# A change to a kernel

A Trainium2 kernel in raw Bass. Each change is traced through the code before it is run; then its result is given, and at the end why.

## The inputs

From the reference program:

~~~python
kernel_name = 'mk_decoder_postln_d1_seqx_r2_754a04'
~~~

The reference program's inputs, by name, type and shape:

~~~text
x: float32 [4, 2048, 512]
ctx_1024: float32 [4, 154, 512]
fside_1x16xSxS2_0: float32 [1, 16, 2048, 154]
L0_attn_Wq: float32 [512, 512]
L0_attn_Wk: float32 [512, 512]
L0_attn_fc1_w: float32 [16, 1]
L0_attn_fc1_b: float32 [16]
L0_attn_fc2_w: float32 [512, 16]
L0_attn_fc2_b: float32 [512]
L0_xattn_w_out: float32 [512, 512]
L0_ffn_W_in: float32 [512, 2048]
L0_ffn_b_in: float32 [2048]
L0_ffn_W_out: float32 [2048, 512]
L0_ffn_b_out: float32 [512]
~~~

## The kernel

This version passes the check below. Parts that the changes do not touch are left out, as marked.

~~~python
import numpy as np
import concourse.bass as bass
from concourse import mybir
from collections import namedtuple
from contextlib import ExitStack
F32 = mybir.dt.float32
F16 = mybir.dt.float16
BF16 = mybir.dt.bfloat16
ALU = mybir.AluOpType
ACT = mybir.ActivationFunctionType
AX = mybir.AxisListType
RMAX = bass.bass_isa.ReduceOp.max
P = 128
BATCH, SEQ, DIM = 4, 2048, 512
KEYS = 154
HEADS = 16
# ... lines 17 to 20 left out
BLK = 512
# ... lines 22 to 30 left out
def self_attention_stage(nc, x_rows, x_cols, wq_cols, wk_cols, fc1_w, fc1_b, fc2_stack, fc2_select,
                         rope_cos, rope_sin, causal_bias, identity, key_stack, key_blocks, ks_dram, kb_dram, x1_rows, bias_rows, b_rows, rows_in,
                         block, sems):
    BLOCKS = SEQ // BLK
# ... lines 35 to 41 left out
    with ExitStack() as ctx:
        def sb(name, shape, dt):
            return ctx.enter_context(nc.sbuf_tensor(name, shape, dt))
        def sem(name):
            return sems.enter_context(nc.semaphore(name))
# ... lines 47 to 50 left out
        xc = sb("xc", [P, 2, KC, BLK], F32)
        x_hi = sb("x_hi", [P, 2, KC, BLK], F16)
        x_lo = sb("x_lo", [P, 2, KC, BLK], F16)
        raw = sb("raw", [P, 2, KC, BLK], BF16)
        rope_t = sb("rope_t", [P, 4, 2, BLK], BF16)
# ... lines 56 to 67 left out
        qT = sb("qT", [P, 2, KC, BLK], BF16)
# ... lines 69 to 73 left out
        hT = sb("hT", [FC2_ROWS, BLK], BF16)
# ... lines 75 to 82 left out
        kb_stage = sb("kb_stage", [P, 4 * KEYS], F32)
        ks16 = sb("ks16", [STACK, 4 * KPAD], F16)
        kb16 = sb("kb16", [P, 4 * KEYS], F16)
# ... lines 86 to 88 left out
        ps_proj = [ctx.enter_context(nc.psum_tensor(f"ps_proj{i}", [P, BLK], F32)) for i in range(2)]
# ... lines 90 to 157 left out
        def _(sp):
            sp.dma_start(w_stage[:, 0], wk_cols.rearrange("(c p) o -> p c o", p=P)).then_inc(weights_in[0], 16)
            sp.dma_start(xc[:, 0], x_cols[0, :, 0:BLK].rearrange("(c p) t -> p c t", p=P)).then_inc(xc_in[0], 16)
            sp.dma_start(w_stage[:, 1], wq_cols.rearrange("(c p) o -> p c o", p=P)).then_inc(weights_in[1], 16)
            sp.dma_start(xc[:, 1], x_cols[0, :, BLK:2 * BLK].rearrange("(c p) t -> p c t", p=P)).then_inc(xc_in[1], 16)
            def step(b, j):
                if inside(*at(b, j, 2)) and not (isinstance(b, int) and b < 0):
                    nb, nj = at(b, j, 2)
                    sp.wait_ge(x_lo_ready, b * BLOCKS + j + 1)
                    sp.dma_start(xc[:, nj % 2], x_cols[bass.ds(nb, 1), :, nj * BLK:(nj + 1) * BLK].rearrange(
# ... lines 168 to 177 left out
        def _(pool):
# ... lines 179 to 188 left out
            def root_and_store(b, j):
# ... lines 190 to 195 left out
                pool.dma_start(x1_rows[bass.ds(b, 1), j * BLK:(j + 1) * BLK, :].rearrange("b (t p) d -> p (b t) d", p=P),
                               x1[:, j % 2]).then_inc(x1_out[j % 2], 16)
            def load_keys(b, j):
# ... lines 199 to 202 left out
                pool.dma_start(kb_stage[:], key_blocks[bass.ds(b, 1), :, j * 4 * KEYS:(j + 1) * 4 * KEYS].rearrange(
                    "b r k -> r (b k)")).then_inc(keys_in, 16)
            def split_keys(b, j):
# ... lines 206 to 221 left out
                pool.dma_start(kb_dram[bass.ds(b, 1), :, j * 4 * KEYS:(j + 1) * 4 * KEYS].rearrange(
                    "b r k -> r (b k)"), kb16[:]).then_inc(kb_out, 16)
                load_keys(*at(b, j, 1))
            def load_rows(b, j):
                if isinstance(b, int) and b == BATCH - 1:
                    pool.dma_start(b_rows[:, j], bias_rows[:, j * P:(j + 1) * P, :].rearrange("h p k -> p h k")).then_inc(
# ... lines 228 to 240 left out
        def _(act):
# ... lines 242 to 262 left out
            def attn_relu(b, j):
# ... lines 264 to 269 left out
                act.activation(hT[:, :], ps_h16[0:FC2_ROWS, 0:BLK], ACT.Copy).then_inc(hT_ready, 1)
# ... lines 271 to 319 left out
        def _(dve):
# ... lines 321 to 340 left out
            def rope_parts(b, j, m):
# ... lines 342 to 344 left out
                cos_b, sin_b = (t[:, :, j * BLK:(j + 1) * BLK] for t in (cos_sb, sin_sb))
# ... lines 346 to 353 left out
            def rope_sums(b, j, m):
# ... lines 355 to 357 left out
                if m == 0:
                    dst = kT[:, :, j * BLK:(j + 1) * BLK]
# ... lines 360 to 492 left out
        def _(pe):
# ... lines 494 to 509 left out
            def scores(b, j, lo, hi):
# ... lines 511 to 514 left out
                for s, (i, k0, w) in [(s, piece) for s, piece in enumerate(PIECES) if piece[0] // 4 == j][lo:hi]:
                    if counts(b * NPIECE + s - 1):
                        pe.wait_ge(exp_done, b * NPIECE + s - 1)
                    for h in range(0, w, BLK):
                        wh = min(BLK, w - h)
# ... lines 520 to 570 left out
Lasting = namedtuple("Lasting", "ident_f ident_h amax_run b_in_sb amax1 w_scale col_scale ax_all x_scale b_rows bt_main")
CrossAttentionTail = namedtuple("CrossAttentionTail", "sp pool act dve pe quarters first biased lg_done mx_ready amax_part "
                                "x2_out last_maximum")
def cross_attention_stage(nc, x1_rows, ks_dram, kb_dram, v_main, v_tail, bias_rows, bias_main, bias_tail,
                          w_out, identity, x2_rows, rows_in, block, done, sems, shared):
    UNITS = BATCH * SEQ // BLK
    BLOCKS = SEQ // BLK
    SCALE = float(HD) ** -0.5
    WSCALE = 64.0
    with ExitStack() as ctx:
        def sb(name, shape, dt):
            return ctx.enter_context(nc.sbuf_tensor(name, shape, dt))
        def sem(name):
            return sems.enter_context(nc.semaphore(name))
        def pair(name):
            return [sem(f"{name}{i}") for i in range(2)]
        ident_f, ident_h, b_rows, bt_main = shared.ident_f, shared.ident_h, shared.b_rows, shared.bt_main
        qs = sb("qs", [P, 2, HEADS, BLK], F16)
        kb = sb("kb", [P, 2, HEADS * KEYS], F16)
# ... lines 590 to 599 left out
        bt_tail = sb("bt_tail", [P, GROUPS, BLK], F32)
        logit = sb("logit", [P, 4, BLK], F32)
        pT = sb("pT", [P, 2, 5, BLK], F32)
# ... lines 603 to 606 left out
        combT = sb("combT", [P, 2, 2, KC, BLK], F16)
# ... lines 608 to 620 left out
        ps_w = ctx.enter_context(nc.psum_tensor("ps_w", [P, 512], F32))
# ... lines 622 to 638 left out
        mx_done = sem("mx_done")
# ... lines 640 to 660 left out
        QUARTERS = 4 * UNITS
        TAIL = QUARTERS - 4
# ... lines 663 to 667 left out
        def over_quarters(lo, hi, quarter):
            for q in range(lo, hi):
                quarter(q // 4, q % 4, (q // 4) % 2)
        def over_spans(lo, hi, quarter):
            for q in range(lo, hi):
                quarter(q // 16, q // 4 % 4, q % 4)
# ... lines 674 to 682 left out
        def _(sp):
# ... lines 684 to 722 left out
            def load_bias(s, g):
                sp.dma_start(bt_main[:, g], bias_main[4 * g:4 * g + 4].rearrange("h k (s t) -> k h s t", t=BLK)[
                    :, :, bass.ds(s, 1), :].rearrange("k h s t -> k h (s t)")).then_inc(bt_in[g], 16)
                sp.dma_start(bt_tail[:, g], bias_tail[g].rearrange("k (s t) -> k s t", t=BLK)[
                    :, bass.ds(s, 1), :].rearrange("k s t -> k (s t)")).then_inc(bt_in[g], 16)
            def load_kb(b, e):
                sp.dma_start(kb[:, e], kb_dram[b]).then_inc(kb_in[e], 16)
# ... lines 730 to 745 left out
            def quarter(s, b, i):
                n = 4 * s + b
                if 4 * n + i == -7:
                    sp.wait_ge(ident_ready, 2)
                turn_heads(*span_at(s, b, i, 6))
                turn_stack(*span_at(s, b, i, 4))
                if 4 * n + i >= -5:
                    load_x1(*span_at(s, b, i, 7))
                if 4 * n + i == -3:
                    for j in range(2):
                        sp.wait_ge(done.x1_out[j], 16 * done.blocks // 2)
                    sp.wait_ge(done.ks_out, 16 * done.blocks)
                    sp.wait_ge(done.kb_out, 16 * done.blocks)
                    load_bias(0, 0)
                if 4 * n + i == -2:
                    load_v(0, 0)
                    load_bias(0, 1)
                    load_kb(1, 1)
                if n < 0:
                    return
                load_residual(*span_at(s, b, i, -6))
                if isinstance(s, int) and n == 0 and i < 2:
                    load_bias(0, 2 + i)
                if isinstance(s, int) and n == 0 and i == 2:
                    w_chunks = w_out.rearrange("(c p) n -> p c n", p=P)
                    sp.dma_start(y[:], w_chunks[:, 0:2]).then_inc(wo_in, 16)
                    sp.dma_start(x2t[:], w_chunks[:, 2:4]).then_inc(wo_in, 16)
                if isinstance(s, int) and n >= UNITS:
                    return
                if i == 0 and not (isinstance(s, int) and n >= UNITS - 2):
                    sp.wait_ge(mx_done, 32 * (n + 1))
                    load_kb((b + 2) % BATCH, b % 2)
                if i == 1 and not last(n):
                    if not first(n):
                        sp.wait_ge(pv_done, 8 * n)
                    load_ks((b + 1) % BATCH, (b + 1) % 2)
                    load_v((b + 1) % BATCH, (b + 1) % 2)
                if not (isinstance(s, int) and s == UNITS // BATCH - 1) and b == BATCH - 1 and i >= 1:
                    sp.wait_ge(biased, 5 * (4 * n + i))
                    load_bias(s + 1, i - 1)
                if not first(n) and b == 0 and i == 0:
                    sp.wait_ge(biased, 20 * n)
                    load_bias(s, GROUPS - 1)
            for q in range(-8, TAIL):
                quarter(q // 16, q // 4 % 4, q % 4)
            rest["sp"] = lambda q: quarter(q // 16, q // 4 % 4, q % 4)
        @block.gpsimd
        def _(pool):
            pool.wait_ge(done.rope_ready, 2 * done.blocks)
            pool.memset(minus_half[:], -0.5).then_inc(half_set, 1)
            def load_rows(s, t):
                pool.dma_start(b_rows[:, t], bias_rows.rearrange("h (s t p) k -> t p h s k", t=4, p=P)[
# ... lines 798 to 839 left out
            def quarter(s, b, i):
                n = 4 * s + b
                combined_low(*span_at(s, b, i, -2))
                reciprocal_root(*span_at(s, b, i, -7))
                finish(*span_at(s, b, i, -7))
                low_half(*span_at(s, b, i, 6))
                if isinstance(s, int) and not 0 <= n < 4 * (UNITS // BATCH - 1):
                    pass
                elif b == 2:
                    pool.wait_ge(mx_done, 8 * (4 * (n + 1) + i + 1))
                    load_rows(s + 1, i)
            over_spans(LEAD, -5, quarter)
            done.last["split_keys"]()
            over_spans(-5, -4, quarter)
            done.last["load_rows"]()
            done.last["root_and_store"]()
            over_spans(-4, TAIL, quarter)
            rest["pool"] = lambda q: quarter(q // 16, q // 4 % 4, q % 4)
        @block.scalar
        def _(act):
# ... lines 860 to 901 left out
            def quarter(n, i, e):
                copy_combined(*at(n, i, -3), (e + (i - 3) // 4) % 2)
                weights(n, i, 0)
                weights(n, i, 1)
                weights(n, i, 2)
                combined_high(*at(n, i, -2))
                weights(n, i, 3)
                stack_halves(*at(n, i, 6))
                weights(n, i, 4)
                token_half(*at(n, i, 7))
            over_quarters(LEAD, -5, quarter)
            done.last["exps"]()
            done.last["attn_relu"]()
            over_quarters(-5, -4, quarter)
            for t in range(4):
                done.last["squares"](t)
            over_quarters(-4, TAIL, quarter)
            rest["act"] = lambda q: quarter(q // 4, q % 4, (q // 4) % 2)
        @block.vector
        def _(dve):
            def maximum(nu, t, k):
# ... lines 923 to 928 left out
                dve.tensor_reduce(stack[:, t % 2, 2 * k:2 * k + 2, 3 * HD], ps_m[k % 2][:, 0:2 * KEYS].rearrange(
# ... lines 930 to 961 left out
            def residual(nu, t):
# ... lines 963 to 970 left out
                dve.scalar_tensor_tensor(out=y[:, s], in0=ps_w[:], scalar=1.0 / WSCALE, in1=xres[:, s],
# ... lines 972 to 982 left out
            dve.tensor_copy(ident_h[:], ident_f[:]).then_inc(ident_ready, 1)
# ... lines 984 to 1003 left out
            def quarter(n, i, e):
                if first(n) and i == 3:
                    split_w_out()
                for k in range(8):
                    maximum(*at(n, i, 5), k)
                    if k < 5:
                        add_bias(n, i, k)
                    if k == 1:
                        normalise(*at(n, i, -2), 1)
                    if k == 7:
                        residual(*at(n, i, -6))
                    if k == 5:
                        normalise(*at(n, i, -1), 0)
                    if k == 6:
                        magnitude(*at(n, i, -8))
# ... lines 1019 to 1022 left out
            over_quarters(LEAD, -4, quarter)
            done.last["residual"]()
            over_quarters(-4, -3, quarter)
            done.last["variance"]()
            done.last["normalise"]()
            over_quarters(-3, TAIL, quarter)
            rest["dve"] = lambda q: quarter(q // 4, q % 4, (q // 4) % 2)
            rest["last_maximum"] = last_maximum
        @block.tensor
        def _(pe):
            def max_pair(nu, t, eu, k):
# ... lines 1034 to 1038 left out
                    pe.wait_ge(kb_in[eu], 16 * (nu // 2 + 1))
                    pe.wait_ge(rows_in[t], 16 * (nu // 4 + 1))
                if not (isinstance(tile, int) and 8 * tile + k < 2):
                    pe.wait_ge(mx_ready, 8 * tile + k - 1)
                out = ps_m[k % 2][:, 0:2 * KEYS]
                pe.matmul(out, q_heads[:, t % 2, (k // 2) * P:(k // 2 + 1) * P],
                          kb[:, eu, 2 * k * KEYS:(2 * k + 2) * KEYS], start=True, stop=False)
                pe.matmul(out, ident_h[:], b_rows[:, t, 2 * k:2 * k + 2, :],
                          start=False, stop=True).then_inc(mx_done, 1)
            def logits(n, e, g, k):
                if not inside(n, g):
                    return
                at = 20 * n + 5 * g + k
                if first(n) and g == 0 and k == 0:
                    pe.wait_ge(done.exp_done, done.pieces)
                    pe.wait_ge(done.y_ready, 4 * done.blocks)
                    pe.wait_ge(done.hT_ready, done.blocks)
                if g == 0 and k == 0:
                    pe.wait_ge(st_in[0], 32 * (n + 1))
                    pe.wait_ge(st_in[1], 32 * (n + 1))
                    pe.wait_ge(ks_in[e], 32 * (n // 2 + 1))
                if not (isinstance(at, int) and at < 2):
                    pe.wait_ge(biased, at - 1)
                out = ps_l[(5 * g + k) % 2]
                if k == 0:
                    for j in range(4):
                        mm = pe.matmul(out[KTAIL * j:KTAIL * (j + 1), :], ks[:, e, 4 * g + j, P:KPAD],
                                       qs[0:STACK, e, 4 * g + j, :], start=True, stop=True)
                else:
                    mm = pe.matmul(out[:, :], ks[:, e, 4 * g + k - 1, 0:P], qs[0:STACK, e, 4 * g + k - 1, :],
                                   start=True, stop=True)
                mm.then_inc(lg_done, 1)
            def values(nu, g, eu, t, part):
                if not inside(nu, g):
                    return
                c = t // 2
                at = 2 * (4 * nu + g) + c
                if part == 0 and t % 2 == 0:
                    pe.wait_ge(exp_done, 5 * (4 * nu + g + 1))
                    pe.wait_ge(v_in[eu], 32 * (nu // 2 + 1))
                    if not (isinstance(at, int) and at < 2):
                        pe.wait_ge(comb_ready, at - 1)
                base = (t % 2) * 4 * VW
                tok = slice(t * P, (t + 1) * P)
                if part == 0:
                    pe.matmul(ps_o[c][:, base:base + 4 * VW], pT[:, g % 2, 0, tok], vt[:, eu, g, :],
                              start=(t % 2 == 0), stop=False, skip_group_check=True)
                else:
                    h = part - 1
                    mm = pe.matmul(ps_o[c][:, base + h * VW:base + (h + 1) * VW], pT[:, g % 2, part, tok],
                                   vm[:, eu, 4 * g + h, :], start=False, stop=(part == 4 and t % 2 == 1),
                                   skip_group_check=True)
                    if part == 4 and t % 2 == 1:
                        mm.then_inc(pv_done, 1)
            def transpose_combined(nu, g):
                if not inside(nu, g):
                    return
                pe.wait_ge(comb_split, 4 * nu + g + 1)
                if not first(4 * nu + g):
                    pe.wait_ge(ct_ready, 4 * nu + g)
                for a, half in enumerate((comb_hi, comb_lo)):
                    for t in range(4):
                        mm = pe.transpose(ps_t16[:, (4 * a + t) * P:(4 * a + t + 1) * P], half[:, t // 2, t % 2, :],
                                          ident_h[:])
                mm.then_inc(ct_done, 1)
            def project(nu, t, eu, c):
                if not inside(nu, t):
                    return
                tile = 4 * nu + t
                if c == 0:
                    pe.wait_ge(ct_ready, 4 * (nu + 1))
                    if first(tile):
                        pe.wait_ge(wo_ready, 4)
                    if not first(tile):
                        pe.wait_ge(y_ready, tile)
                for a, w in ((0, wo_hi), (1, wo_hi), (0, wo_lo)):
                    mm = pe.matmul(ps_w[:], combT[:, eu, a, c, t * P:(t + 1) * P], w[:, c, :],
                                   start=(c == 0 and a == 0 and w is wo_hi), stop=(c == KC - 1 and w is wo_lo))
                if c == KC - 1:
                    mm.then_inc(w_done, 1)
# ... lines 1119 to 1128 stand in the diff
                    for v in range(20 * k // 8, 20 * (k + 1) // 8):
                        values(*group, v // 5, v % 5)
                    if k == 0:
                        transpose_combined(*at(n, i, -3))
                    if k in PROJECT_AT:
                        project(*tile, PROJECT_AT.index(k))
            done.last["transpose_pre"]()
# ... lines 1136 to 1142 stand in the diff
def feed_forward_stage(nc, x2_rows, w_in_rows, b_in, w_out_rows, b_out, hidden, resid, out, block, sems, shared, tail):
    NBLK = BATCH * SEQ // BLK
    FC = FF // P
    FG = FC // 4
    ROUND = 1.5 * 2.0 ** 23
    A_MAX, W_MAX, TINY = 32767.0, 127.0, 1e-8
    x2_blocks = x2_rows.rearrange("b (n t p) d -> (b n) p t d", t=4, p=P)
    out_blocks = out.rearrange("b (n t p) d -> (b n) p t d", t=4, p=P)
    with ExitStack() as outer:
        def keep(name, shape, dt):
            return outer.enter_context(nc.sbuf_tensor(name, shape, dt, side="right"))
        w2 = keep("w2", [P, FC, DIM], F16)
        row_scale = keep("row_scale", [P, FC], F32)
        amax2 = keep("amax2", [P, FC], F32)
        amax_h = keep("amax_h", [P, 1], F32)
        w2_max = keep("w2_max", [P, 1], F32)
        hT = keep("hT4", [P, FG, 4, BLK], F32)
        hT_in = [sems.enter_context(nc.semaphore(f"hT_in{g}")) for g in range(FG)]
        with ExitStack() as ctx:
            def sb(name, shape, dt):
                return ctx.enter_context(nc.sbuf_tensor(name, shape, dt))
            def sem(name):
                return sems.enter_context(nc.semaphore(name))
            def pair(name):
                return [sem(f"{name}{i}") for i in range(2)]
            ident_h, amax_run_x = shared.ident_h, shared.amax_run
            b_in_sb, amax1, w_scale, col_scale = shared.b_in_sb, shared.amax1, shared.w_scale, shared.col_scale
            ax_all, x_scale = shared.ax_all, shared.x_scale
            w_stage = shared.bt_main
            w1 = shared.b_rows[:].rearrange("p t h k -> p (t h k)")[:, 0:KC * FF].rearrange("p (c f) -> p c f", c=KC)
            xb = sb("xb", [P, 2, 4, DIM], F32)
            x_hi = sb("x_hi3", [P, 2, 4, DIM], F16)
            x_lo = sb("x_lo3", [P, 2, 4, DIM], F16)
            w_pair = sb("w_int", [P, 2, 4, DIM], F16)
            x_int = sb("x_int", [P, 4, DIM], F32)
            xT = sb("xT", [P, 2, 2, 4, KC, P], F16)
            h = sb("h", [P, FG, 4, BLK], F32)
            xres = sb("xres3", [P, 4, DIM], F32)
            b_out_sb = sb("b_out_sb", [P, DIM], F32)
            w2_amax_t = sb("w2_amax_t", [P, 1], F32)
            w2_rec = sb("w2_rec", [P, 1], F32)
            amax_t = sb("amax_t3", [P, 1], F32)
            amax_run = sb("amax_run3", [P, 1], F32)
            w_int = [w_pair[:, 0], w_pair[:, 1], x_hi[:, 1], x_lo[:, 1]]
            ps_t = [ctx.enter_context(nc.psum_tensor(f"ps_t3{i}", [P, 512], F32)) for i in range(2)]
            ps_h = [ctx.enter_context(nc.psum_tensor(f"ps_h3{i}", [P, BLK], F32)) for i in range(4)]
            consts_in = sem("consts_in3")
            amax_set = sem("amax_set")
            b_out_in = sem("b_out_in")
            xres_ready = sem("xres_ready3")
            xres_out = sem("xres_out3")
            w_in_sem = [sem(f"w_stage_in{g}") for g in range(FG)]
            amax_ready = sem("amax_ready3")
            w_scaled = sem("w_scaled")
            w_shifted = sem("w_shifted")
            w2_shifted = sem("w2_shifted")
            w_int_ready = sem("w_int_ready")
            wT_done = sem("wT_done")
            wT_ready = sem("wT_ready")
            reduced = sem("reduced")
            scale_step = sem("scale_step")
            w2_step = sem("w2_step")
            xb_in = pair("xb_in")
            x_shifted = sem("x_shifted")
            x_hi_ready = sem("x_hi_ready3")
            x_lo_ready = sem("x_lo_ready3")
            xT_in = pair("xT_in")
            h_done = sem("h_done")
            h_ready = sem("h_ready")
            h_max = sem("h_max")
            h_run = sem("h_run")
            h_out = [sem(f"h_out{g}") for g in range(FG)]
            @block.sync
            def _(sp):
                def turn(n, e):
                    if not (isinstance(n, int) and n < 2):
                        sp.wait_ge(h_done, 16 * (n - 1))
                    for a, (half, ready) in enumerate(((x_hi, x_hi_ready), (x_lo, x_lo_ready))):
                        sp.wait_ge(ready, n + 1)
                        sp.dma_start_transpose(xT[:, e, a].rearrange("p t c r -> p (t c) r"),
# ... lines 1223 to 1261 left out
            def _(pool):
# ... lines 1263 to 1301 left out
            def _(act):
# ... lines 1303 to 1335 left out
            def _(dve):
# ... lines 1337 to 1440 left out
            def _(pe):
                def transpose_weights(k):
# ... lines 1443 to 1445 left out
                    for c in range(KC):
                        mm = pe.transpose(ps_t[k % 2][:, :].bitcast(F16)[:, c * P:(c + 1) * P],
                                          w_int[k // 4][:, k % 4, c * P:(c + 1) * P], ident_h[:])
# ... lines 1449 to 1475 left out
        with ExitStack() as ctx:
            def sb(name, shape, dt):
                return ctx.enter_context(nc.sbuf_tensor(name, shape, dt))
            def sem(name):
                return sems.enter_context(nc.semaphore(name))
# ... lines 1481 to 1491 left out
            g_hi = sb("g_hi", [P, 2, FC, BLK], F16)
            g_lo = sb("g_lo", [P, 2, FC, BLK], F16)
# ... lines 1494 to 1515 left out
            def _(sp):
# ... lines 1517 to 1539 left out
            def _(pool):
# ... lines 1541 to 1560 left out
            def _(act):
# ... lines 1562 to 1592 left out
            def _(dve):
# ... lines 1594 to 1668 left out
            def _(pe):
# ... lines 1670 to 1687 left out
def build(nc, x_rows, x_cols, wq_cols, wk_cols, fc1_w, fc1_b, fc2_stack, fc2_select, rope_cos, rope_sin, causal_bias,
# ... lines 1689 to 1693 left out
    kb_dram = nc.dram_tensor("kb_dram", (BATCH, P, HEADS * KEYS), F16).ap()
    hidden = nc.dram_tensor("hidden", (BATCH * SEQ // BLK, 4, P, 4, BLK), F32).ap()
    resid = nc.dram_tensor("resid", (BATCH * SEQ // BLK, P, 4, DIM), F32).ap()
    with nc.Block() as block, ExitStack() as sems:
        def lasting(name, shape, dt, **where):
            return sems.enter_context(nc.sbuf_tensor(name, shape, dt, **where))
        rows_in = [sems.enter_context(nc.semaphore(f"rows_in{t}")) for t in range(4)]
        b_rows = lasting("b_rows", [P, 4, HEADS, KEYS], F16, side="right")
        done = self_attention_stage(nc, x_rows, x_cols, wq_cols, wk_cols, fc1_w, fc1_b, fc2_stack, fc2_select, rope_cos,
                                    rope_sin, causal_bias, identity, key_stack, key_blocks, ks_dram, kb_dram, x1_rows,
                                    bias_rows, b_rows, rows_in, block, sems)
        shared = Lasting(ident_f=lasting("ident_f2", [P, P], F32), ident_h=lasting("ident_h", [P, P], F16),
# ... lines 1706 to 1708 left out
                         x_scale=lasting("x_scale", [P, 1], F32), b_rows=b_rows,
                         bt_main=lasting("bt_main", [P, GROUPS, 4, BLK], F32, side="right"))
# ... lines 1711 to 1717 left out
def host_arrays(**inputs):
# ... lines 1719 to 1722 left out
    ctxk = arr["ctx_1024"].reshape(BATCH, KEYS, HEADS, HD)
    by_dim = ctxk.transpose(0, 3, 2, 1)
    key_stack = np.zeros((BATCH, STACK, HEADS, KPAD), np.float32)
    for r in range(3):
        key_stack[:, r * HD:(r + 1) * HD, :, :KEYS] = by_dim
    key_stack[:, 3 * HD, :, :KEYS] = 1.0
    key_blocks = np.zeros((BATCH, 4, HD, GROUPS, 4, KEYS), np.float32)
# ... lines 1730 to 1733 left out
    tail = KEYS - P
# ... lines 1735 to 1739 left out
    out = dict(
        key_stack=key_stack.reshape(BATCH, STACK, HEADS * KPAD),
        key_blocks=key_blocks.reshape(BATCH, P, HEADS * KEYS),
# ... lines 1743 to 1780 left out
~~~

## The check

Each version is built for the chip and then run in the instruction-level simulator with its race detector on. The run must end, and the outputs must be finite and agree with the reference within bounds. A version can fail by a data race, a semaphore race, a deadlock, NaN or inf, wrong values, a read of memory that it has not written, or a refusal by the build. The simulator fills memory that was never written with NaN and refuses most reads of bytes that still belong to an earlier tile.

## Change 1, to the kernel above

~~~diff
--- before.py
+++ after.py
@@ -1119,10 +1119,14 @@
             PROJECT_AT = (1, 3, 5, 7)
             pe.wait_ge(ident_ready, 1)
             pe.wait_ge(done.raw_ready, done.jobs)
-            def quarter(n, i, e):
+            def keep_busy(times):
+                for _ in range(times):
+                    pe.matmul(ps_w[:, 0:3 * KEYS], ident_h[:], b_rows[:, 0, 0:3, :], start=True, stop=True)
+            def quarter(n, i, e, fill=0):
                 group = (*at(n, i, -1), (e + (i - 1) // 4) % 2)
                 tile = (*at(n, i, -6), (e + (i - 6) // 4) % 2)
                 for k in range(8):
+                    keep_busy(fill)
                     max_pair(*at(n, i, 5), (e + (i + 5) // 4) % 2, k)
                     if k < 5:
                         logits(n, e, i, k)
@@ -1136,7 +1140,10 @@
             over_quarters(LEAD, -4, quarter)
             for t in range(4):
                 done.last["second_layer"](t)
-            over_quarters(-4, TAIL, quarter)
+            over_quarters(-4, -2, quarter)
+            over_quarters(-2, 0, lambda n, i, e: quarter(n, i, e, 1))
+            over_quarters(0, 1, lambda n, i, e: quarter(n, i, e, 2))
+            over_quarters(1, TAIL, quarter)
             rest["pe"] = lambda q: quarter(q // 4, q % 4, (q // 4) % 2)
     return CrossAttentionTail(quarters=range(TAIL, QUARTERS + 9), first=TAIL, biased=biased, lg_done=lg_done,
                               mx_ready=mx_ready, amax_part=amax_part, x2_out=x2_out, **rest)
~~~

### Trace

1. The diff, in order.
- `keep_busy(times)` is new: a PE matmul into `ps_w[:, 0:462]`, stationary `ident_h`, moving `b_rows[:, 0, 0:3, :]`, `start=True, stop=True`, with no wait and no increment.
- `quarter` gains `fill=0` and calls `keep_busy(fill)` at the head of each k.
- `over_quarters(-4, TAIL)` is split into [-4,-2), [-2,0) with fill 1, [0,1) with fill 2, and [1,TAIL).

2. Loop coverage. TAIL = 4·16−4 = 60. The four ranges give -4,-3 | -2,-1 | 0 | 1..59, each once and in order. At q = -2 the lambda passes n=-1, i=2, e=1, as before. `rest["pe"]` passes three arguments, so fill is 0. Added matmuls: 8+8+16 = 32.

3. Legality. `ident_h` is [128,128] F16. The moving slice is [128,3,154] F16, 3·154 = 462 columns. The output is [128,462] F32, 1848 bytes inside a 2048-byte bank. `max_pair` has the same form with two rows and a 2-D output of 308. The engine limit of 512 moving columns holds.

4. Are the operands written before q = -2? PE runs `pe.wait_ge(ident_ready, 1)` ahead of the loops, and `tensor_copy(ident_h...)` increments it. For `b_rows[:, 0]`, `max_pair` at q = -5 is tile 0, t=0, with `pe.wait_ge(rows_in[t], 16 * (nu // 4 + 1))`, so 16 on `rows_in[0]`. That wait precedes q = -2 on the same queue. The rows cover all 128 partitions and all heads.

5. Can `b_rows[:, 0]` be overwritten during the fill? Pool reloads at b == 2; for s=0, n=2, i=0 it waits `mx_done` ≥ 8·(12+1) = 104. The 104th increment belongs to tile 12, which PE issues at q = 7. The last filler is at q = 0, k = 7, and the Trainium skill's tensor-engine page says matmuls start and complete in program order. The reload comes later.

6. Does the filler disturb a result in `ps_w`? `project` uses tile q−6, so its first write is at q = 6. Its first matmul has `start=True` over all 512 columns. By the Trainium skill's PSUM page that clears the bank's bits and overwrites, so the filler leaves nothing. DVE's `residual` also uses q−6, so it reads no `ps_w` at q ≤ 0. `w_done` is not incremented by the filler, so its counts hold.

7. Does `ps_w` share a bank with a self-attention tensor still being read? The stage-one tensors beyond `ps_proj` and the order of the bank allocations are left out. The explicit waits for `exp_done`, `y_ready` and `hT_ready` sit in `logits` at q = 0, k = 0, after the fillers at q = -2 and -1 and after the first two at q = 0. So the filler reaches the bank before those waits, and other edges have to be found.

8. Projection readers: `pe.wait_ge(done.raw_ready, done.jobs)` precedes every quarter. Second-layer reader: DVE runs `done.last["residual"]()` between its quarters -5 and -4, then variance and normalise before quarter -3. Before the first filler, PE has issued `max_pair` for tile 2, k=7, at q = -3, waiting `mx_ready` ≥ 8·2+7−1 = 22. Tile 2's maxima belong to DVE quarter -3, behind the stage-one residual and normalise. The skill's memory page gives VectorE's queue as strict FIFO. So the last PSUM read of that residual is behind the wait.

9. Score and hidden readers on ACT: `exps` then `attn_relu` are issued before ACT quarter -5. `attn_relu` ends with the copy to `hT` that increments `hT_ready`. The second layer takes `hT` and the residual takes its product; the lines of `second_layer` are left out, but PE issues it before quarter -4 and DVE's residual depends on it. The chain exps → attn_relu → second_layer → residual → `mx_ready` 22 → filler therefore covers these reads, whichever bank `ps_w` got. Nothing in the printed DVE order after quarter -3 reads a stage-one bank.

10. Deadlock and neighbours. The filler waits on nothing and signals nothing, so no cycle can form. `max_pair` and `logits` write `ps_m` and `ps_l`, different tensors, so the one-shot group in `ps_w` meets no open group.

11. Weighing: the riskiest access is the write to `ps_w` at q = -2, ahead of the explicit `logits` waits. The line that closes it is `pe.wait_ge(mx_ready, 8 * tile + k - 1)` for tile 2, together with DVE's order. A residual doubt stays over the unprinted bank layout and `second_layer`'s waits. The forecast is a pass.

Verdict before the run: it passes the check (chance of passing: 83 in 100).

### Result

The version passed the check. It also gave the right result on a Trainium2 chip.

## Why change 1 passed

A near version failed with a data race:

~~~text
RaceCondition: Single-core race (core 0)
WRITE(kb) without proper synchronization with prior op READ(kb) which is PE instruction #2491, but this WRITE is only synchronized with PE instructions through #2463. The current op is SDMA packets on HWDGE queue of SP (qSPDynamicHW) engines 0,1,2,3,4,5,6,7,8,9,10,11,12,13,14,15 (#67 on engine 0).
Prior Instruction I-12685 :  PE Matmult out=[dt.float32@ps_w_set:[[512, 128], [1, 512]]] in=[dt.float16@kb_set:[[4928, 128], [1, 512]], dt.float16@ident_h_set:[[128, 128], [1, 128]]] start_tensor_calc=True stop_tensor_calc=True tile_size=(128, 128) tile_position=(0, 0) 
[cut]
~~~

From that version to this one:

~~~diff
--- before.py
+++ after.py
@@ -1122,11 +1122,11 @@
             def keep_busy(times):
                 for _ in range(times):
-                    pe.matmul(ps_w[:], ident_h[:], kb[:, 0, 0:BLK], start=True, stop=True)
+                    pe.matmul(ps_w[:, 0:3 * KEYS], ident_h[:], b_rows[:, 0, 0:3, :], start=True, stop=True)
             def quarter(n, i, e, fill=0):
                 group = (*at(n, i, -1), (e + (i - 1) // 4) % 2)
                 tile = (*at(n, i, -6), (e + (i - 6) // 4) % 2)
                 for k in range(8):
+                    keep_busy(fill)
                     max_pair(*at(n, i, 5), (e + (i + 5) // 4) % 2, k)
-                    keep_busy(fill)
                     if k < 5:
                         logits(n, e, i, k)
~~~

The filler could most easily have broken by outliving its moving operand. It carries no increment, so a reload is ordered after it through a later PE instruction's increment, here that of a later `max_pair`, whose `mx_done` increment comes after it in PE program order. The Trainium skill's tensor-engine page says matmuls start and complete in that order.

Here the operand is `b_rows[:, 0, 0:3, :]`. Its first printed reload in this stage, Pool's `load_rows(s + 1, i)`, has n = 2, i = 0 and waits for `mx_done` of 8·(12+1) = 104. PE makes that increment at q = 7, k = 7; the last filler is at q = 0, k = 7.

The near version read `kb[:, 0, 0:BLK]`. SP runs `sp.wait_ge(mx_done, 32 * (n + 1))` and, at n = 0, `load_kb((b + 2) % BATCH, b % 2)` refills slot 0 after 32 increments. The 32nd is tile 3, k = 7, at q = -2. The filler after the `max_pair` of tile 4, k = 7, at q = -1, and those at q = 0, were not covered: `turn_heads` for tile 6, which SP runs before this reload, waits for `mx_done` of 40, reached by that `max_pair`. The message names the pair: a matmul reading `kb` into `ps_w`, #2491, against a DMA write synchronised only through #2463. That the write is this n = 0 reload is likely.

The operand swap decides the case. Moving the call alone leaves the fillers at q = 0 exposed (not run).

The trace in hindsight. Step 5 decided it: the reload needs `mx_done` 104, reached at q = 7, while fillers end at q = 0. Recounted: 8+8+16 = 32 fillers, 462 columns, 1848 bytes, `mx_ready` 22 from tile 2, k = 7, and TAIL = 60.

Steps 7 to 9 rest on the left-out bank layout and the left-out lines of `second_layer`; step 9 also passes over `done.last["squares"]`. Step 8 assumes that the left-out lines of `maximum` increment `mx_ready`. Step 4 leaves which `ident_ready` increment comes first unexamined. The clean simulator run settles the ordering doubt for that build; the chip run separately gave the right result.

To carry over. When an unsignalled filler matmul is added, find the next DMA reload of its operand and the count that reload waits for. Check that PE issues the increment reaching that count after the last filler.
